# Splitting the weight marking of the edge-table pass between VectorE and ScalarE, and single-chunk trips in the fallback edge sum

A Trainium2 kernel in raw Bass, reviewed for correctness before it was run.

## The reference

~~~python
import numpy as np
import jax
import jax.numpy as jnp
def _softmax(x, axis=-1):
    return jax.nn.softmax(x, axis=axis)
def _gelu(x):
    return jax.nn.gelu(x, approximate=True)
def _silu(x):
    return jax.nn.silu(x)
def _sigmoid(x):
    return jax.nn.sigmoid(x)
def _layernorm(x, axis=-1, eps=1e-05):
    m = jnp.mean(x, axis=axis, keepdims=True)
    v = jnp.var(x, axis=axis, keepdims=True)
    return (x - m) / jnp.sqrt(v + eps)
def _scatter_add(tgt, idx, src, axis=0):
    return tgt.at[idx].add(src)
def _segment_sum(src, seg, n):
    return jax.ops.segment_sum(src, seg, n)
kernel_name = 'mk_gnn_resnorm_d4_gnn_r16_47c2c6'
def setup_inputs(seed: int=0):
    np.random.seed(seed)
    _w = jnp.asarray
    def _rec_inputs():
        import jax
        import jax.numpy as jnp
        _gk = jax.random.key(seed)
        x = -0.0002117 + 1 * jax.random.normal(jax.random.fold_in(_gk, 1), (12500, 128), jnp.float32)
        src = jax.random.randint(jax.random.fold_in(_gk, 2), (200000,), 0, 12500, jnp.int32)
        dst = jax.random.randint(jax.random.fold_in(_gk, 3), (200000,), 0, 12500, jnp.int32)
        _o = jnp.argsort(dst, stable=True)
        src = src[_o]
        dst = dst[_o]
        edge_type_8 = jax.random.randint(jax.random.fold_in(_gk, 13), (200000,), 0, 8, jnp.int32)
        edge_weight = jax.random.uniform(jax.random.fold_in(_gk, 14), (200000,), jnp.float32, 0.0, 1)
        return (x, src, dst, edge_type_8, edge_weight)
    x, src, dst, edge_type_8, edge_weight = _rec_inputs()
    def _L0_gnn_setup():
        import jax, jax.numpy as jnp
        import numpy as np
        N_NODES = 12500
        N_EDGES = 400000
        NUM_CLASS = 128
        HIDDEN = 256
        def spmm(edge_row, edge_col, edge_val, m):
            gathered = edge_val[:, None] * m[edge_col]
            return jax.ops.segment_sum(gathered, edge_row, num_segments=N_NODES)
        key = jax.random.key(seed)
        k1, k2, k3, k4, k5, k6 = jax.random.split(key, 6)
        x = jax.random.normal(k1, (N_NODES, NUM_CLASS), dtype=jnp.float32)
        edge_row = jax.random.randint(k2, (N_EDGES,), 0, N_NODES, dtype=jnp.int32)
        edge_col = jax.random.randint(k3, (N_EDGES,), 0, N_NODES, dtype=jnp.int32)
        edge_val = jax.random.uniform(k4, (N_EDGES,), dtype=jnp.float32)
        W1 = jax.random.normal(k5, (NUM_CLASS, HIDDEN), dtype=jnp.float32) / np.sqrt(NUM_CLASS)
        W2 = jax.random.normal(k6, (HIDDEN, NUM_CLASS), dtype=jnp.float32) / np.sqrt(HIDDEN)
        return {'x': x, 'edge_row': edge_row, 'edge_col': edge_col, 'edge_val': edge_val, 'W1': W1, 'W2': W2}
    _L0_gnn_all = _L0_gnn_setup()
    _L0_gnn_in = {k: v for k, v in _L0_gnn_all.items() if k in ('W1', 'W2')}
    del _L0_gnn_all
    def _L1_gnn_setup():
        import jax, jax.numpy as jnp
        import numpy as np
        N_NODES = 6250
        N_EDGES = 37500
        IN_FEAT = 128
        OUT_FEAT = 128
        NUM_RELS = 8
        NUM_BASES = 4
        key = jax.random.key(seed)
        ks = jax.random.split(key, 8)
        h = jax.random.normal(ks[0], (N_NODES, IN_FEAT), dtype=jnp.float32)
        weight = jax.random.normal(ks[1], (NUM_BASES, IN_FEAT, OUT_FEAT), dtype=jnp.float32) * (1.0 / np.sqrt(IN_FEAT))
        w_comp = jax.random.normal(ks[2], (NUM_RELS, NUM_BASES), dtype=jnp.float32) * (1.0 / np.sqrt(NUM_BASES))
        root_weight = jax.random.normal(ks[3], (IN_FEAT, OUT_FEAT), dtype=jnp.float32) * (1.0 / np.sqrt(IN_FEAT))
        bias = jnp.zeros((OUT_FEAT,), dtype=jnp.float32)
        src = jax.random.randint(ks[4], (N_EDGES,), 0, N_NODES, dtype=jnp.int32)
        dst = jax.random.randint(ks[5], (N_EDGES,), 0, N_NODES, dtype=jnp.int32)
        rel_type = jax.random.randint(ks[6], (N_EDGES,), 0, NUM_RELS, dtype=jnp.int32)
        return {'h': h, 'weight': weight, 'w_comp': w_comp, 'root_weight': root_weight, 'bias': bias, 'src': src, 'dst': dst, 'rel_type': rel_type}
    _L1_gnn_all = _L1_gnn_setup()
    _L1_gnn_in = {k: v for k, v in _L1_gnn_all.items() if k in ('weight', 'w_comp', 'root_weight', 'bias')}
    del _L1_gnn_all
    def _L2_gnn_setup():
        import jax, jax.numpy as jnp
        import numpy as np
        SQRT_C = 1.0
        EPS = 1e-15
        MAX_TANH_ARG = 15.0
        def _artanh(x):
            x = jnp.clip(x, -1.0 + 1e-07, 1.0 - 1e-07)
            return jnp.arctanh(x)
        def logmap0(x):
            norm = jnp.maximum(jnp.linalg.norm(x, axis=-1, keepdims=True), EPS)
            return _artanh(SQRT_C * norm) * x / (SQRT_C * norm)
        def expmap0(u):
            norm = jnp.maximum(jnp.linalg.norm(u, axis=-1, keepdims=True), EPS)
            t = jnp.clip(SQRT_C * norm, -MAX_TANH_ARG, MAX_TANH_ARG)
            return jnp.tanh(t) * u / (SQRT_C * norm)
        key = jax.random.key(seed)
        kx, kw, ks, kd, ke = jax.random.split(key, 5)
        N, E, D = (6250, 100000, 128)
        x = 0.03 * jax.random.normal(kx, (N, D), dtype=jnp.float32)
        W = jax.random.normal(kw, (D, D), dtype=jnp.float32) / np.sqrt(D)
        b = jnp.zeros((D,), dtype=jnp.float32)
        edge_src = jax.random.randint(ks, (E,), 0, N, dtype=jnp.int64)
        edge_dst = jax.random.randint(kd, (E,), 0, N, dtype=jnp.int64)
        edge_w = jax.random.uniform(ke, (E,), dtype=jnp.float32) / 16.0
        return {'x': x, 'W': W, 'b': b, 'edge_src': edge_src, 'edge_dst': edge_dst, 'edge_w': edge_w}
    _L2_gnn_all = _L2_gnn_setup()
    _L2_gnn_in = {k: v for k, v in _L2_gnn_all.items() if k in ('W', 'b')}
    del _L2_gnn_all
    def _L3_gnn_setup():
        import jax, jax.numpy as jnp
        import numpy as np
        N_NODES = 6250
        N_EDGES = 100000
        F_IN = 128
        HEADS = 8
        C_HEAD = 16
        NEG_SLOPE = 0.2
        key = jax.random.key(seed)
        ks = jax.random.split(key, 5)
        x = jax.random.normal(ks[0], (N_NODES, F_IN), dtype=jnp.float32)
        edge_index = jax.random.randint(ks[1], (2, N_EDGES), 0, N_NODES, dtype=jnp.int64)
        W = jax.random.normal(ks[2], (F_IN, HEADS * C_HEAD), dtype=jnp.float32) * 0.05
        att_src = jax.random.normal(ks[3], (HEADS, C_HEAD), dtype=jnp.float32) * 0.1
        att_dst = jax.random.normal(ks[4], (HEADS, C_HEAD), dtype=jnp.float32) * 0.1
        bias = jnp.zeros((HEADS * C_HEAD,), dtype=jnp.float32)
        return {'x': x, 'edge_index': edge_index, 'W': W, 'att_src': att_src, 'att_dst': att_dst, 'bias': bias}
    _L3_gnn_all = _L3_gnn_setup()
    _L3_gnn_in = {k: v for k, v in _L3_gnn_all.items() if k in ('W', 'att_src', 'att_dst', 'bias')}
    del _L3_gnn_all
    return {'x': x, 'src': src, 'dst': dst, 'edge_type_8': edge_type_8, 'edge_weight': edge_weight, 'L0_gnn_W1': _L0_gnn_in['W1'], 'L0_gnn_W2': _L0_gnn_in['W2'], 'L1_gnn_weight': _L1_gnn_in['weight'], 'L1_gnn_w_comp': _L1_gnn_in['w_comp'], 'L1_gnn_root_weight': _L1_gnn_in['root_weight'], 'L1_gnn_bias': _L1_gnn_in['bias'], 'L2_gnn_W': _L2_gnn_in['W'], 'L2_gnn_b': _L2_gnn_in['b'], 'L3_gnn_W': _L3_gnn_in['W'], 'L3_gnn_att_src': _L3_gnn_in['att_src'], 'L3_gnn_att_dst': _L3_gnn_in['att_dst'], 'L3_gnn_bias': _L3_gnn_in['bias']}
def reference(x, src, dst, edge_type_8, edge_weight, L0_gnn_W1, L0_gnn_W2, L1_gnn_weight, L1_gnn_w_comp, L1_gnn_root_weight, L1_gnn_bias, L2_gnn_W, L2_gnn_b, L3_gnn_W, L3_gnn_att_src, L3_gnn_att_dst, L3_gnn_bias):
    import jax
    import jax.numpy as jnp
    def _L0_gnn_ref(x, edge_row, edge_col, edge_val, W1, W2):
        import jax, jax.numpy as jnp
        import numpy as np
        N_NODES = 12500
        N_EDGES = 400000
        NUM_CLASS = 128
        HIDDEN = 256
        def spmm(edge_row, edge_col, edge_val, m):
            gathered = edge_val[:, None] * m[edge_col]
            return jax.ops.segment_sum(gathered, edge_row, num_segments=N_NODES)
        h = spmm(edge_row, edge_col, edge_val, x @ W1)
        h = jax.nn.relu(h)
        out = spmm(edge_row, edge_col, edge_val, h @ W2)
        return out
    def _L1_gnn_ref(h, weight, w_comp, root_weight, bias, src, dst, rel_type):
        import jax, jax.numpy as jnp
        import numpy as np
        N_NODES = 6250
        N_EDGES = 37500
        IN_FEAT = 128
        OUT_FEAT = 128
        NUM_RELS = 8
        NUM_BASES = 4
        B, I, O = weight.shape
        R = w_comp.shape[0]
        W = (w_comp @ weight.reshape(B, I * O)).reshape(R, I, O)
        proj = jnp.einsum('ni,rio->nro', h, W)
        msg = proj[src, rel_type]
        agg = jax.ops.segment_sum(msg, dst, num_segments=h.shape[0])
        out = h @ root_weight + agg + bias
        return jax.nn.relu(out)
    def _L2_gnn_ref(x, W, b, edge_src, edge_dst, edge_w):
        import jax, jax.numpy as jnp
        import numpy as np
        SQRT_C = 1.0
        EPS = 1e-15
        MAX_TANH_ARG = 15.0
        def _artanh(x):
            x = jnp.clip(x, -1.0 + 1e-07, 1.0 - 1e-07)
            return jnp.arctanh(x)
        def logmap0(x):
            norm = jnp.maximum(jnp.linalg.norm(x, axis=-1, keepdims=True), EPS)
            return _artanh(SQRT_C * norm) * x / (SQRT_C * norm)
        def expmap0(u):
            norm = jnp.maximum(jnp.linalg.norm(u, axis=-1, keepdims=True), EPS)
            t = jnp.clip(SQRT_C * norm, -MAX_TANH_ARG, MAX_TANH_ARG)
            return jnp.tanh(t) * u / (SQRT_C * norm)
        N = x.shape[0]
        h = logmap0(x)
        h = h @ W + b
        msgs = edge_w[:, None] * h[edge_src]
        h = jax.ops.segment_sum(msgs, edge_dst, num_segments=N)
        h = jax.nn.relu(h)
        h = expmap0(h)
        h = jax.nn.relu(h)
        return h
    def _L3_gnn_ref(x, edge_index, W, att_src, att_dst, bias):
        import jax, jax.numpy as jnp
        import numpy as np
        N_NODES = 6250
        N_EDGES = 100000
        F_IN = 128
        HEADS = 8
        C_HEAD = 16
        NEG_SLOPE = 0.2
        N = x.shape[0]
        H, C = att_src.shape
        xp = (x @ W).reshape(N, H, C)
        a_src = jnp.einsum('nhc,hc->nh', xp, att_src)
        a_dst = jnp.einsum('nhc,hc->nh', xp, att_dst)
        src, dst = (edge_index[0], edge_index[1])
        e = jax.nn.leaky_relu(a_src[src] + a_dst[dst], NEG_SLOPE)
        m = jax.ops.segment_max(e, dst, num_segments=N)
        m = jnp.where(jnp.isfinite(m), m, jnp.zeros_like(m))
        ex = jnp.exp(e - m[dst])
        denom = jax.ops.segment_sum(ex, dst, num_segments=N)
        alpha = ex / (denom[dst] + 1e-16)
        msg = xp[src] * alpha[:, :, None]
        out = jax.ops.segment_sum(msg, dst, num_segments=N).reshape(N, H * C)
        return out + bias
    edge_index = jnp.stack([src, dst])
    x = _layernorm(x + _L0_gnn_ref(x, src, dst, edge_weight, L0_gnn_W1, L0_gnn_W2), axis=-1)
    x = _layernorm(x + _L1_gnn_ref(x, L1_gnn_weight, L1_gnn_w_comp, L1_gnn_root_weight, L1_gnn_bias, src, dst, edge_type_8), axis=-1)
    x = _layernorm(x + _L2_gnn_ref(x, L2_gnn_W, L2_gnn_b, src, dst, edge_weight), axis=-1)
    x = _layernorm(x + _L3_gnn_ref(x, edge_index, L3_gnn_W, L3_gnn_att_src, L3_gnn_att_dst, L3_gnn_bias), axis=-1)
    return x
_drawn_inputs = setup_inputs
def setup_inputs(seed=0):
    import zlib
    import numpy as np
    out = dict(_drawn_inputs(seed))
    spreads = {'L1_gnn_bias': (0.0, 0.349), 'L2_gnn_b': (0.0, 0.468), 'L3_gnn_bias': (0.0, 0.1)}
    factors = {'L3_gnn_att_src': 3.832, 'L3_gnn_att_dst': 8.0}
    for name, (base, spread) in spreads.items():
        noise = np.random.default_rng([zlib.crc32(name.encode()), seed]).standard_normal(out[name].shape)
        drawn = base * np.exp(spread * noise) if base else spread * noise
        out[name] = jnp.asarray(drawn.astype(out[name].dtype))
    for name, factor in factors.items():
        out[name] = (out[name] * factor).astype(out[name].dtype)
    return out
~~~

## The kernel before

This version passed the check below.

Parts that the change does not touch are left out, as marked.

~~~python
import numpy as np
from contextlib import ExitStack
import concourse.bass as bass
from concourse import mybir
F32 = mybir.dt.float32
I32 = mybir.dt.int32
BF16 = mybir.dt.bfloat16
ALU = mybir.AluOpType
ACT = mybir.ActivationFunctionType
AX = mybir.AxisListType
P = 128
N = 12500
E = 200000
D = 128
HID = 256
RELS, BASES = 8, 4
HEADS, CH = 8, 16
K = 8
GE = K * P
NG = -(-E // GE)
RING = 4
assert NG % RING == 0
CHUNKS = NG * K
EB = -(-CHUNKS // P)
EC = EB * P
FULL = E // P
REST = E - FULL * P
LAST_ROW = FULL - (EB - 1) * P
WIN = P
TILES = -(-N // P)
BT = 7
BW = BT * P
NB = TILES // BT
assert NB * BT == TILES and NB % 2 == 0
TAIL = N - (TILES - 1) * P
NPAD = (TILES + 1) * P
ROW5 = D + HEADS
SW = 2 * P
SJ = 7
SG = -(-N // (SW * SJ))
AW = SG * SJ
GC = 28
HS = P // 2
JQ = (2, 2)
JP = (SJ - JQ[0], SJ - JQ[1])
QA = (0, JQ[0])
QP = JQ[0] + JQ[1]
GB = -(-(-(-E // P)) // GC)
assert GB % 4 == 0 and (GB + 1) * GC <= EC and AW * SW <= NPAD and AW <= P
CELLS = SG * GB * SJ
CT = -(-(CELLS + 2 * SJ) // P)
BC = SJ * P
PC = (JP[0] * P, JP[1] * P)
TOP = TILES * P - SW
OFF = 1.0e6
FG = 7
FB = 4
FR = GB - FG * FB
FK = 4
FN = FG * AW
FC = FN * FB
FT = -(-(FC + 2 * FB) // P)
FU = 7
FT7 = AW // FU
FA = (1, 3, 5, 6)
FM = len(FA)
FS = FG * FT7 * FM
FE = FR * GC
assert FE <= FS * FK <= EC and AW % FU == 0 and FM == 4
BIG = 1.0e30
EPS = 1e-5
NEG = 0.2
CLIP = float(np.float32(1.0 - 1e-7))
ME, DEN, STW = 0, 8, 16
AD = 32
AHEAD = 3
def gnn_kernel(nc, x, src, dst, edge_type_8, edge_weight, W1, W2, Vb, w_comp, root, bias1,
# ... lines 78 to 80 left out
    with ctx:
        def sb(name, shape, dt=F32):
            return ctx.enter_context(nc.sbuf_tensor(name, shape, dt))
        def sem(name):
            if name not in sems:
                sems[name] = ctx.enter_context(nc.semaphore(name))
            return sems[name]
        gcn_table = nc.dram_tensor("gcn_table", (NPAD, D), F32, kind="Internal").ap()
        rel_table = nc.dram_tensor("rel_table", (TILES * P * RELS, D), F32, kind="Internal").ap()
        hyp_table = nc.dram_tensor("hyp_table", (TILES * P, D), F32, kind="Internal").ap()
        att_table = nc.dram_tensor("att_table", (TILES * P, ROW5), F32, kind="Internal").ap()
        rows0 = nc.dram_tensor("rows0", (NPAD, D), F32, kind="Internal").ap()
        xparts = nc.dram_tensor("xparts", (TILES * P, 3 * D), BF16, kind="Internal").ap()
        srow = nc.dram_tensor("srow", (FT * P * P,), BF16, kind="Internal").ap()
        run_tabs = nc.dram_tensor("run_tabs", (P, 2 * FC), F32, kind="Internal").ap()
        drow = nc.dram_tensor("drow", (CT * P * P,), BF16, kind="Internal").ap()
        rows1 = nc.dram_tensor("rows1", (TILES * P, D), F32, kind="Internal").ap()
        rows2 = nc.dram_tensor("rows2", (TILES * P, D), F32, kind="Internal").ap()
        rows3 = nc.dram_tensor("rows3", (TILES * P, D), F32, kind="Internal").ap()
        acc = sb("acc", [P, NPAD])
        state = sb("state", [P, NPAD])
        ring = sb("ring", [P, RING, K, ROW5])
        idx = sb("idx", [P, RING, K], I32)
        sel = sb("sel", [P, 2, K, WIN])
        srcT = sb("srcT", [P, EC])
# ... lines 106 to 156 left out
        psum = ctx.enter_context(nc.psum_tensor("psum", [P, 8, 512], F32))
# ... lines 158 to 181 left out
        for name in ("load", "copied", "made", "fin", "dve", "pe", "act", "pool", "issued",
# ... lines 183 to 192 left out
            sem(name)
        def edges(ap, row0, n):
            return ap[row0 * P:(row0 + n) * P]
        def raw(i):
# ... lines 197 to 200 left out
        LISTS = ((RS, srcT), (R5, relT), (RD, dstT), (RW, wT), (R6, startT), (R7, lastT))
        QUARTERS = -(-EB // 4)
        with nc.Block() as block:
# ... lines 204 to 234 left out
            def _(act):
# ... lines 236 to 239 left out
                for table in (rows0, gcn_table):
                    act.dma_start(table[NPAD - P:NPAD, :], acc[:, 0:D]).then_inc(padded, 16)
                act.wait_ge(sem("load"), 12 * 16)
                act.wait_ge(sem("copied"), 26 * 16)
# ... lines 244 to 261 left out
            def _(dve):
# ... lines 263 to 296 left out
                NL = len(LISTS) * QUARTERS
# ... lines 298 to 333 left out
            def _(pe):
# ... lines 335 to 348 left out
                NL = len(LISTS) * QUARTERS
# ... lines 350 to 386 left out
        def start_rounds(positions=False, clear_acc=True):
# ... lines 388 to 404 left out
            fence()
        def gather_engines(block, table, list_T, width, more=0, between=()):
            def stage_index(n, u, act):
                act.wait_ge(sem("slot"), n + 1)
# ... lines 409 to 411 left out
            def _(pool):
# ... lines 413 to 431 left out
                for u in range(RING):
                    pool.wait_ge(sem(f"g{u}"), (NG // RING + (u < more)) * 16 * K)
                pool.dma_reset(range(sem("g0").num, sem("g3").num + 1))
            return stage_index
        def gather_pass(table, list_T, weights):
            with nc.Block() as block:
                stage_index = gather_engines(block, table, list_T, D)
# ... lines 439 to 444 left out
                def _(dve):
                    def select(n, v):
                        dve.wait_ge(sem("slot"), n + 3)
                        for k in range(K):
# ... lines 449 to 452 left out
                            else:
                                ins = nc.vector.tensor_scalar(sel[:, v, k, :], iota_row[:, :], t,
                                                              weights[:, bass.ds(n * K + k, 1)],
                                                              ALU.is_equal, ALU.mult)
                        ins.then_inc(sem("selected"), 1)
                    nc.vector.memset(sq[:, 0:1], 0.0).then_inc(sem("added"), 2)
                    select(0, 0)
# ... lines 460 to 470 left out
                def _(pe):
                    pe.sem_inc(sem("slot"), RING)
                    with pe.Fori(0, NG // RING) as it:
                        for u in range(RING):
                            n = it * RING + u
                            pe.wait_ge(sem(f"g{u}"), it * (16 * K) + 16 * K)
                            pe.wait_ge(sem("selected"), n + 1)
                            pe.wait_ge(sem("added"), n + 1)
                            for k in range(K):
# ... lines 480 to 484 left out
        def rounds_w():
            return nc.values_load(rounds[0:1, 0:1], min_val=1, max_val=TILES)
        def segment_sum(table, list_T, weights):
            start_rounds()
            with nc.Fori(0, rounds_w()):
                round_setup(WIN, False)
                gather_pass(table, list_T, weights)
        def rows_of(table, b):
            return table[bass.ds(b * BW, BW), :].rearrange("(t p) f -> p t f", p=P)
        def tiles(ap, f=D):
            return ap.rearrange("p (t f) -> p t f", f=f)
        tabS = state[:, 0:CELLS]
# ... lines 497 to 512 left out
        GA = GC * AW
# ... lines 514 to 538 left out
        FETCH = (SG * GB // 2 + 1) * QP
        fetch = state[:, NPAD - FETCH:NPAD]
        spread = tout_flat[0:GC, 0:GC * P // 2].bitcast(BF16).rearrange("p (c e) -> p c e", e=P)
        PT = 2
        PIECES = TILES // PT
# ... lines 544 to 546 left out
        def edge_tables(table):
            with nc.Block() as block:
                @block.vector
                def _(dve):
# ... lines 551 to 588 left out
                    c(nc.vector.tensor_scalar(
                        spread, iota_row[0:GC, 0:GC].unsqueeze(2).to_broadcast([GC, GC, P]),
                        iota_col[0:GC, :], None, ALU.is_equal))
                @block.tensor
                def _(pe):
# ... lines 594 to 598 left out
            CB = 10
            CNT, TAB = 3, 4
# ... lines 601 to 603 left out
            with nc.Block() as block:
                @block.vector
                def _(dve):
                    def one_hot(g, v):
                        nc.vector.tensor_tensor(
                            hots[v], srcwin[:, bass.ds(g * GC, GC)].unsqueeze(2).to_broadcast([P, GC, AW]),
                            iota_row[:, 0:AW].unsqueeze(1).to_broadcast([P, GC, AW]), ALU.is_equal
                        ).then_inc(sem("onehot"), 1)
                    dve.sem_inc(sem("prod"), 1)
                    dve.sem_inc(sem("weighed"), 1)
                    one_hot(0, 0)
                    c = Chain(dve, "dve")
                    with dve.Fori(0, GB // 2) as it:
                        c.loop(it, 8)
                        for v in range(2):
                            g = it * 2 + v
                            dve.wait_ge(sem("fcode"), g + 1)
                            dve.wait_ge(sem("weighed"), g + 1)
                            one_hot(g + 1, 1 - v)
                            dve.wait_ge(sem("ranked"), g + 3)
                            dve.wait_ge(sem("onehot"), g + 1)
                            for b in range(-(-GC // CB)):
                                c0, c1 = b * CB, min(GC, (b + 1) * CB)
                                ins = nc.vector.tensor_tensor(
                                    at_rank[:, c0:c1, :],
                                    rank_cols(c0, c1).rearrange("p (c a) -> p c a", a=AW),
                                    hots[v][:, c0:c1, :], ALU.mult)
                            ins.then_inc(sem("prod"), 1)
                            dve.wait_ge(sem("prod"), g + 2)
                            cols = bass.ds(g * GC, GC)
                            place_i = place[2].bitcast(I32)
                            shift = whole.bitcast(I32)[:, cols]
                            c(nc.vector.tensor_reduce(place[0], at_rank, axis=AX.X, op=ALU.add))
                            c(nc.vector.tensor_copy(place_i, place[0]))
                            c(nc.vector.tensor_tensor(place_i, place_i, shift, ALU.logical_shift_right))
                            c(nc.vector.tensor_scalar(place_i, place_i, 255, None, ALU.bitwise_and))
                            nc.vector.tensor_copy(rank[:, cols], place_i)
                            nc.vector.scalar_tensor_tensor(
                                out=place[1], in0=shift, scalar=float(HS // 8), in1=place_i,
                                op0=ALU.mult, op1=ALU.add).then_inc(sem("inrank"), 1)
                            dve.wait_ge(sem("tbuilt"), g + 1)
                            dve.wait_ge(sem("inrank"), g + 1)
                            nc.vector.tensor_tensor(
                                slots[v], place[1].unsqueeze(2).to_broadcast([P, GC, P]),
                                iota_row[:, :].unsqueeze(1).to_broadcast([P, GC, P]), ALU.is_equal
                            ).then_inc(sem("slotted"), 1)
                            nc.vector.tensor_tensor(
                                marked[v][:, 1, :, :], hots[v],
                                wT[:, bass.ds(g * GC, GC)].unsqueeze(2).to_broadcast([P, GC, AW]),
                                ALU.mult).then_inc(sem("weighed"), 1)
                        c.end()
                @block.gpsimd
                def _(pool):
                    def pack(g, v):
                        pool.wait_ge(sem("onehot"), g + 1)
                        pool.wait_ge(sem("ranked"), g + 1)
                        nc.gpsimd.tensor_tensor(
                            packs[v], hots[v],
                            packing[:, bass.ds(g * GC, GC)].unsqueeze(2).to_broadcast([P, GC, AW]),
                            ALU.mult).then_inc(sem("packed"), 1)
                        pool.wait_ge(sem("cntb"), g + 2)
                        nc.gpsimd.tensor_tensor(before_b[:, 1, :], counts_f, before_b[:, 0, :], ALU.subtract
                                                ).then_inc(sem("resid"), 1)
                    c = Chain(pool, "pool")
                    def piece(j, v, loaded):
                        x = piece_x[v]
                        pool.wait_ge(sem(f"xin{v}"), loaded)
                        pool.wait_ge(sem("kept0"), j * 16 + 16)
                        pool.sem_inc(sem("issued"), 1)
                        c(nc.gpsimd.tensor_copy(piece_parts[:, 0, :, :], x))
                        c(nc.gpsimd.tensor_tensor(x, x, piece_parts[:, 0, :, :], ALU.subtract))
                        pool.sem_inc(sem("issued"), 1)
                        c(nc.gpsimd.tensor_copy(piece_parts[:, 1, :, :], x))
                        nc.gpsimd.tensor_tensor(piece_parts[:, 2, :, :], x, piece_parts[:, 1, :, :],
                                                ALU.subtract).then_inc(sem("parts"), 1)
                    pool.sem_inc(sem("resid"), 1)
                    pack(0, 0)
# ... lines 681 to 692 left out
                def _(sp):
                    def load(j, v):
                        sp.wait_ge(sem("parts"), j + 1)
                        sp.dma_start(piece_x[v], table[bass.ds(j * (PT * P), PT * P), :].rearrange(
                            "(t p) f -> p t f", p=P)).then_inc(sem(f"xin{v}"), 16)
                    def keep(j):
# ... lines 699 to 718 left out
                def _(pe):
# ... lines 720 to 743 left out
                    with pe.Fori(0, GB // 2) as it:
                        for v in range(2):
                            g = it * 2 + v
                            ranks(g + 1, 1 - v)
                            pe.wait_ge(sem("slotted"), g + 1)
                            pe.wait_ge(sem("weighed"), g + 2)
                            pe.wait_ge(sem("fcode"), g + 2)
                            pe.wait_ge(sem("tsaved"), g + 1)
                            for c in range(GC):
                                last = nc.tensor.matmul(
                                    psum[:, TAB + v, 0:2 * AW].rearrange("p (v a) -> p v a", v=2),
                                    slots[v][:, c, :], marked[v][:, :, c, :],
                                    start=(c == 0), stop=(c == GC - 1))
                            last.then_inc(sem("tbuilt"), 1)
                @block.scalar
                def _(act):
                    def counts_out(g):
                        act.wait_ge(sem("counts"), g + 1)
                        nc.scalar.activation(counts_f, psum[0:GC, CNT, 0:AW], ACT.Copy)
                        nc.scalar.activation(before_b[:, 0, :], psum[0:GC, CNT, 0:AW], ACT.Copy
                                             ).then_inc(sem("cntb"), 1)
                    def codes(g, v):
                        act.wait_ge(sem("onehot"), g + 1)
                        act.wait_ge(sem("tbuilt"), g + 1)
                        for c in range(GC):
                            last = nc.scalar.activation(marked[v][:, 0, c, :], hots[v][:, c, :], ACT.Copy,
                                                        scale=code[:, bass.ds(g * GC + c, 1)])
                        last.then_inc(sem("fcode"), 1)
                    act.sem_inc(sem("tsaved"), 2)
                    act.sem_inc(sem("fcode"), 1)
                    counts_out(0)
                    codes(0, 0)
                    with act.Fori(0, GB // 2) as it:
                        for v in range(2):
                            g = it * 2 + v
                            act.wait_ge(sem("ranked"), g + 3)
                            counts_out(g + 1)
                            codes(g + 1, 1 - v)
                            act.wait_ge(sem("tbuilt"), g + 3)
                            for i, tab in ((0, tabS), (1, tabW)):
                                last = nc.scalar.activation(
                                    cells(tab)[:, :, bass.ds(g, 1), :],
                                    psum[:, TAB + v, i * AW:(i + 1) * AW].rearrange(
                                        "p (g b j) -> p g b j", b=1, j=SJ), ACT.Copy)
                            last.then_inc(sem("tsaved"), 1)
            fence()
# ... lines 790 to 799 left out
            with nc.Block() as block:
                @block.vector
                def _(dve):
# ... lines 803 to 807 left out
                    c(nc.vector.scalar_tensor_tensor(out=tabS, in0=node[:, 0:CELLS], scalar=-float(SW),
                                                     in1=tabS, op0=ALU.mult, op1=ALU.add))
                    c(nc.vector.tensor_scalar(tabS[HS:P, :], tabS[HS:P, :], float(P), None, ALU.subtract))
                    for q in range(FG):
                        for i, tab in ((0, tabS), (1, node[:, 0:CELLS])):
                            to = (near if i == 0 else ahead[:, 0:FC])[:, q * FC // FG:(q + 1) * FC // FG]
                            ins = nc.vector.tensor_copy(
                                to.rearrange("p (g j i) -> p g j i", j=SJ, i=FB),
                                cells(tab)[:, :, FR + q * FB:FR + (q + 1) * FB, :].rearrange(
                                    "p g i j -> p g j i"))
                    c(ins)
                    nc.vector.memset(near[:, FC:FT * P], 0.0).then_inc(sem("made"), 1)
                    c(nc.vector.tensor_reduce(bad[:, 2:3], rank[:, 0:GB * GC], axis=AX.X, op=ALU.max))
                    c(nc.vector.tensor_scalar(bad[:, 0:1], bad[:, 0:1], 0.0, None, ALU.is_lt))
                    c(nc.vector.tensor_scalar(bad[:, 1:2], bad[:, 1:2], float(SW - 1), None, ALU.is_gt))
                    c(nc.vector.tensor_scalar(bad[:, 2:3], bad[:, 2:3], float(HS - 1), None, ALU.is_gt))
                    c(nc.vector.tensor_tensor(bad[:, 0:1], bad[:, 0:1], bad[:, 1:2], ALU.add))
                    c(nc.vector.tensor_tensor(bad[:, 0:1], bad[:, 0:1], bad[:, 2:3], ALU.add))
                    c(nc.vector.tensor_scalar(bad[:, 3:4], bad[:, 3:4], float(WIN - 1), None, ALU.is_gt))
                    c(nc.vector.tensor_tensor(bad[:, 0:1], bad[:, 0:1], bad[:, 3:4], ALU.add))
                    nc.vector.memset(small[:, 8:9], 0.0).then_inc(sem("made"), 1)
                    dve.wait_ge(sem("pe"), 1)
                    c(nc.vector.tensor_scalar(fast[:, :], psum[:, 7, 0:1], 0.0, fast[:, :],
                                              ALU.is_equal, ALU.mult))
                    c(nc.vector.tensor_scalar(slow[:, :], fast[:, :], -1.0, 1.0, ALU.mult, ALU.add))
                    for i, most in ((0, TILES), (1, P), (2, NG)):
                        c(nc.vector.tensor_scalar(rounds[0:1, i:i + 1], slow[0:1, :], float(most - 1), 1.0,
                                                  ALU.mult, ALU.add))
                    c(nc.vector.tensor_scalar(tabW, tabW, fast[:, :], None, ALU.mult))
                    for q in range(FG):
                        to = ahead[:, FC + q * FC // FG:FC + (q + 1) * FC // FG]
                        ins = nc.vector.tensor_copy(
                            to.rearrange("p (g j i) -> p g j i", j=SJ, i=FB),
                            cells(tabW)[:, :, FR + q * FB:FR + (q + 1) * FB, :].rearrange("p g i j -> p g j i"))
                    ins.then_inc(sem("made"), 1)
                    dve.wait_ge(sem("tbuilt"), -(-(CT + FT) // 4))
                    indirect = cells(node[:, 0:CELLS])[:, :, :, min(JP):SJ]
                    c(nc.vector.tensor_tensor(
                        indirect, indirect,
                        gbase.unsqueeze(1).unsqueeze(3).to_broadcast([P, SG, GB, SJ - min(JP)]), ALU.add))
                    pairs = node[:, 0:CELLS].rearrange("p (q v j) -> p q v j", v=2, j=SJ)
                    lists = fetch[:, 0:SG * GB // 2 * QP].rearrange("p (q i) -> p q i", i=QP)
                    for v in range(2):
                        c(nc.vector.tensor_scalar(lists[:, :, QA[v]:QA[v] + JQ[v]], pairs[:, :, v, JP[v]:SJ],
# ... lines 852 to 868 left out
                def _(act):
                    for q in range(0, CT + FT, 4):
                        m = min(4, CT + FT - q)
                        act.wait_ge(sem("tbuilt"), q // 4 + 1)
                        nc.scalar.activation(rows_b[:, q * P:(q + m) * P], psum[:, q // 4 % 2, 0:m * P],
                                             ACT.Copy).then_inc(sem("tsaved"), 1)
                @block.sync
                def _(sp):
                    sp.wait_ge(sem("tsaved"), -(-(CT + FT) // 4))
                    for to, t, m in ((drow, 0, CT), (srow, CT, FT)):
                        sp.dma_start(to.rearrange("(t p s) -> p t s", p=P, s=P),
                                     rows_b[:, t * P:(t + m) * P].rearrange("p (t s) -> p t s", s=P)
                                     ).then_inc(sem("stored0"), 16)
                    sp.wait_ge(sem("made"), 4)
                    sp.dma_start(run_tabs, ahead).then_inc(sem("stored0"), 16)
                    sp.wait_ge(sem("stored0"), 48)
            fence()
        def unsorted_sum(table, from_T, to_T):
            key = small[:, 2:10]
            start_rounds()
            with nc.Fori(0, nc.values_load(rounds[0:1, 0:1], min_val=1, max_val=TILES)):
                with nc.Block() as block:
                    @block.vector
                    def _(dve):
                        c = Chain(dve, "dve")
                        c(nc.vector.tensor_copy(base_i[:, NG:NG + 1], wround[0:1, :]))
                        c(nc.vector.tensor_scalar(small[:, 1:2], fast[:, :], OFF, wround[:, :],
                                                  ALU.mult, ALU.add))
                        c(nc.vector.tensor_scalar(wround[:, :], wround[:, :], float(WIN), None, ALU.add))
                fence()
                with nc.Fori(0, nc.values_load(rounds[0:1, 2:3], min_val=1, max_val=NG)) as g:
                    with nc.Block() as block:
                        @block.scalar
                        def _(act):
                            nc.scalar.activation(idx[:, 0, :], from_T[:, bass.ds(g * K, K)], ACT.Copy
                                                 ).then_inc(sem("staged"), 1)
                        @block.gpsimd
                        def _(pool):
                            pool.wait_ge(sem("staged"), 1)
                            for k in range(K):
                                pool.indirect_dma_start(
                                    out=ring[:, 0, k, 0:D], out_offset=None, in_=table,
                                    in_offset=bass.IndirectOffsetOnAxis(ap=idx[:, 0, k:k + 1], axis=0)
                                ).then_inc(sem("g0"), 16)
                            pool.wait_ge(sem("g0"), 16 * K)
                            pool.dma_reset(range(sem("g0").num, sem("g0").num + 1))
                        @block.vector
                        def _(dve):
                            c = Chain(dve, "dve")
                            c(nc.vector.tensor_scalar(key, to_T[:, bass.ds(g * K, K)], small[:, 1:2], None,
                                                      ALU.subtract))
                            for k in range(K):
                                ins = nc.vector.tensor_scalar(sel[:, 0, k, :], iota_row[:, :], key[:, k:k + 1],
                                                              wT[:, bass.ds(g * K + k, 1)],
                                                              ALU.is_equal, ALU.mult)
                            ins.then_inc(sem("selected"), 1)
                            b = dve.value_load(base_i[0:1, NG:NG + 1], min_val=0, max_val=N)
                            dve.wait_ge(sem("summed"), 1)
                            win = acc[:, bass.ds(b, WIN)]
                            c(nc.vector.tensor_tensor(win, win, psum[:, 0, 0:WIN], ALU.add))
                        @block.tensor
                        def _(pe):
                            pe.wait_ge(sem("g0"), 16 * K)
                            pe.wait_ge(sem("selected"), 1)
                            for k in range(K):
                                last = nc.tensor.matmul(psum[:, 0, 0:WIN], ring[:, 0, k, 0:D],
                                                        sel[:, 0, k, :], start=(k == 0), stop=(k == K - 1))
                            last.then_inc(sem("summed"), 1)
                    fence()
        after[0] = 2 * CELLS
        picks = [in_state(SJ * P).rearrange("p (j d) -> p j d", d=P) for _ in range(4)]
        got = [in_state(PC[u % 2]) for u in range(4)]
        assert after[0] <= NPAD - FETCH
        wanted = [sel_flat[:, u * (BC // 2):u * (BC // 2) + PC[u % 2] // 2].bitcast(BF16) for u in range(4)]
        def in_ring(words):
            at, ring_at[0] = ring_at[0], ring_at[0] + words
            assert ring_at[0] <= RING * K * ROW5
            return ring_flat[:, at:at + words]
        ring_at = [0]
        xwin = [in_ring(3 * D).bitcast(BF16).rearrange("p (t i f) -> p t i f", t=2, i=3) for _ in range(4)]
        reach = [in_ring(PC[v]).bitcast(BF16).rearrange("p (t e) -> p t e", t=2) for v in range(2)]
        zeros_b = in_ring(256).bitcast(BF16)
        fetched = [in_ring(JQ[u % 2] * D).rearrange("p (q f) -> p q f", f=D) for u in range(4)]
        SUMS = SJ * SW
        def cell_pass(table):
            sums = [psum[:, 2 * h:2 * h + 2, :].rearrange("p b c -> p (b c)")[:, 0:BC] for h in range(2)]
            rowsP = [psum[:, 4 + 2 * v:6 + 2 * v, :].rearrange("p b c -> p (b c)")[:, 0:PC[v]]
                     for v in range(2)]
            LAST = SG * GB
            IT = GB // 4
            with nc.Block() as block:
                @block.sync
                def _(sp):
                    def load(n, b, u):
                        at = sp.value_load(gbase_i[0:1, bass.ds(b, 1)], min_val=0, max_val=TOP)
                        sp.wait_ge(sem("gat"), n + 1)
                        sp.dma_start(xwin[u].rearrange("p t i f -> p t (i f)"),
# ... lines 966 to 980 left out
                def _(pool):
                    with pool.Fori(0, SG) as sg:
                        with pool.Fori(0, IT) as it:
                            for u in range(4):
# ... lines 985 to 989 left out
                                for q in range(JQ[u % 2]):
                                    pool.indirect_dma_start(
                                        out=fetched[u][:, q, :], out_offset=None, in_=table,
                                        in_offset=bass.IndirectOffsetOnAxis(ap=idx[:, u, q:q + 1], axis=0)
                                    ).then_inc(sem(f"g{u}"), 16)
                    for u in range(4):
# ... lines 996 to 1131 left out
        def forward_setup():
# ... lines 1133 to 1163 left out
            fence()
        def forward_pass(table):
            forward_setup()
            sums = psum[:, 0:2, :].rearrange("p b c -> p (b c)")
# ... lines 1168 to 1176 left out
            with nc.Block() as block:
# ... lines 1178 to 1213 left out
                def _(dve):
# ... lines 1215 to 1230 left out
                    def select(n, j):
                        dve.wait_ge(sem("natsum"), n + 2)
                        for k in range(FK):
                            ins = nc.vector.tensor_scalar(
                                nat_sel[j][:, k, :], iota_row[:, :], dstrel[:, bass.ds(n * FK + k, 1)],
                                wT[:, bass.ds(n * FK + k, 1)], ALU.is_equal, ALU.mult)
                        ins.then_inc(sem("selected"), 1)
                    def add_before(n, j):
                        b = dve.value_load(base_i[0:1, bass.ds(n, 1)], min_val=0, max_val=N)
# ... lines 1240 to 1295 left out
                def _(pe):
# ... lines 1297 to 1320 left out
                    def in_order(n, j, landed):
                        pe.wait_ge(sem("selected"), n + 1)
                        pe.wait_ge(sem("added"), n + 1)
                        pe.wait_ge(sem(f"g{j}"), landed)
# ... lines 1325 to 1462 left out
        def residual_norm(kind, res, store):
            with nc.Block() as block:
                @block.sync
                def _(sp):
                    sp.sem_inc(sem("stored0"), 16)
                    def load(b, u):
                        sp.wait_ge(sem("summed"), b + 1)
                        sp.dma_start(tiles(xblk[:, u, :]), rows_of(res, b)).then_inc(sem(f"xin{u}"), 16)
                    def keep(b):
# ... lines 1472 to 1522 left out
                if kind != "hyp":
                    @block.tensor
                    def _(pe):
                        pe.sem_inc(sem("rowsT"), 2)
                        with pe.Fori(0, NB // 2) as it:
                            for u in range(2):
                                b = it * 2 + u
                                pe.wait_ge(sem("staged"), b + 1)
                                pe.wait_ge(sem("summed"), b + 1)
                                for t in range(BT):
                                    to = pblk(u)[:, t * P:(t + 1) * P]
# ... lines 1534 to 1546 left out
                def _(dve):
# ... lines 1548 to 1550 left out
                    def sums_and_spread(it, u):
# ... lines 1552 to 1568 left out
                        if kind == "att":
# ... lines 1570 to 1580 left out
                            nc.vector.tensor_tensor(
                                tiles(blk), tiles(blk),
                                bias3_s[:, :].unsqueeze(1).to_broadcast([P, BT, D]), ALU.add
                            ).then_inc(sem("summed"), 1)
                        else:
                            nc.vector.memset(small[:, 8:9], 0.0).then_inc(sem("summed"), 1)
                        dve.wait_ge(sem("summed"), b + 3)
                        dve.sem_inc(sem("issued"), 1)
                        for t in range(BT):
# ... lines 1590 to 1595 left out
                    def normalise(it, u):
# ... lines 1597 to 1604 left out
                        c(ins)
                        nc.vector.memset(small[:, 9:10], 0.0).then_inc(sem("normed"), 1)
                    def one(it, u, more):
                        if u == 0:
# ... lines 1609 to 1823 left out
        def relu_rows():
            with nc.Block() as block:
# ... lines 1826 to 1834 left out
                def _(pe):
                    pe.sem_inc(sem("rowsT"), 2)
                    with pe.Fori(0, NB // 2) as it:
                        for u in range(2):
                            b = it * 2 + u
                            pe.wait_ge(sem("staged"), b + 1)
                            pe.wait_ge(sem("summed"), b + 1)
                            for t in range(BT):
                                last = nc.tensor.transpose(pblk(u)[:, t * P:(t + 1) * P],
# ... lines 1844 to 1846 left out
                def _(dve):
                    dve.sem_inc(sem("summed"), 2)
                    with dve.Fori(0, NB // 2) as it:
                        for u in range(2):
                            b = it * 2 + u
                            dve.wait_ge(sem("rowsT"), b + 3)
                            nc.vector.tensor_scalar(acc[:, bass.ds(b * BW, BW)], pblk(u), 0.0, None, ALU.max
                                                    ).then_inc(sem("summed"), 1)
            fence()
        def row_factor(kind):
            with nc.Block() as block:
                @block.vector
                def _(dve):
# ... lines 1860 to 1869 left out
                    c(nc.vector.tensor_scalar(n, n, 1e-30, None, ALU.max))
                    nc.vector.memset(small[:, 8:9], 0.0).then_inc(sem("var"), 1)
                    dve.wait_ge(sem("sdev"), 1)
                    if kind == "log":
# ... lines 1874 to 1882 left out
                        c(nc.vector.tensor_tensor(y, y, z, ALU.mult))
                        nc.vector.memset(small[:, 8:9], 0.0).then_inc(sem("var"), 1)
                        dve.wait_ge(sem("sdev"), 2)
                        c(nc.vector.reciprocal(z, n))
# ... lines 1887 to 1893 left out
                    else:
                        c(nc.vector.tensor_scalar(y, n, 15.0, None, ALU.min))
                        c(nc.vector.reciprocal(z, n))
                        nc.vector.memset(small[:, 8:9], 0.0).then_inc(sem("var"), 1)
                        dve.wait_ge(sem("sdev"), 2)
                        c(nc.vector.tensor_tensor(f, y, z, ALU.mult))
# ... lines 1900 to 1943 left out
        def attention_pass():
            T_BANK, N_BANK, S_BANK, A_BANK, X_BANK, O_BANK, Y_BANK = 0, 1, 2, 4, 5, 6, 7
# ... lines 1946 to 1956 left out
            yS = psum[0:STW, Y_BANK, P:2 * P]
            def heads(ap):
                return ap.rearrange("p (k h) -> p k h", h=HEADS)
            with nc.Block() as block:
# ... lines 1961 to 1963 left out
                def _(act):
# ... lines 1965 to 1983 left out
                    def sel_narrow(n, u):
                        act.wait_ge(sem("selected"), n + 1)
                        if not isinstance(n, int) or n > 0:
                            act.wait_ge(sem("nodemax"), n)
# ... lines 1988 to 2014 left out
                    with act.Fori(0, NG // RING) as it:
                        at = [base_of(it * RING), base_of(it * RING + 1)]
                        for u in range(RING):
                            n = it * RING + u
                            at.append(base_of(n + 2))
                            act.wait_ge(sem("below"), n + 1)
                            nc.scalar.activation(scale, below, ACT.Exp).then_inc(sem("fac"), 1)
                            starts_out(n + 2)
                            stage_index(n + RING, u, act)
# ... lines 2024 to 2039 left out
                def _(dve):
                    c = Chain(dve, "dve")
                    def select(n, u):
                        dve.wait_ge(sem("slot"), n + 1)
                        for k in range(K):
                            ins = nc.vector.tensor_scalar(sel_of[u][:, k, :], iota_row[:, :],
                                                          dstrel[:, bass.ds(n * K + k, 1)], None,
                                                          ALU.is_equal)
                        ins.then_inc(sem("selected"), 1)
                    def scan(n):
                        dve.wait_ge(sem("bstage"), n + 1)
# ... lines 2051 to 2309 left out
LAYERS = 4
NAMES = ("x", "src", "dst", "edge_type_8", "edge_weight", "L0_gnn_W1", "L0_gnn_W2", "L1_gnn_weight",
         "L1_gnn_w_comp", "L1_gnn_root_weight", "L1_gnn_bias", "L2_gnn_W", "L2_gnn_b", "L3_gnn_W",
         "L3_gnn_att_src", "L3_gnn_att_dst", "L3_gnn_bias")
def kernel(**inputs):
# ... lines 2315 to 2318 left out
    for name in NAMES:
        a = np.ascontiguousarray(inputs[name])
        arrays["in_" + name] = a
        args.append(nc.dram_tensor("in_" + name, a.shape, mybir.dt.from_np(a.dtype),
                                   kind="ExternalInput").ap())
    out = nc.dram_tensor("out", (N, D), F32, kind="ExternalOutput").ap()
# ... lines 2325 to 2327 left out
~~~

## The change

In `edge_tables`, the product of the one-hot columns with the edge weights was done wholly on VectorE. The change gives the first `GW` = 14 of 28 chunk columns to ScalarE as scaled copies and leaves the other half on VectorE, to balance the two engines. In `unsorted_sum`, each loop trip now handles one chunk of 128 edges instead of `K` = 8. The single dummy trip taken when the fast path is valid then costs one gather and one matmul instead of eight.

~~~diff
--- before.py
+++ after.py
@@ -39,8 +39,9 @@
 SJ = 7
 SG = -(-N // (SW * SJ))
 AW = SG * SJ
 GC = 28
+GW = GC // 2
 HS = P // 2
 JQ = (2, 2)
 JP = (SJ - JQ[0], SJ - JQ[1])
 QA = (0, JQ[0])
@@ -647,11 +648,11 @@
                                 slots[v], place[1].unsqueeze(2).to_broadcast([P, GC, P]),
                                 iota_row[:, :].unsqueeze(1).to_broadcast([P, GC, P]), ALU.is_equal
                             ).then_inc(sem("slotted"), 1)
                             nc.vector.tensor_tensor(
-                                marked[v][:, 1, :, :], hots[v],
-                                wT[:, bass.ds(g * GC, GC)].unsqueeze(2).to_broadcast([P, GC, AW]),
-                                ALU.mult).then_inc(sem("weighed"), 1)
+                                marked[v][:, 1, GW:GC, :], hots[v][:, GW:GC, :],
+                                wT[:, bass.ds(g * GC + GW, GC - GW)].unsqueeze(2).to_broadcast(
+                                    [P, GC - GW, AW]), ALU.mult).then_inc(sem("weighed"), 1)
                         c.end()
                 @block.gpsimd
                 def _(pool):
                     def pack(g, v):
@@ -767,8 +768,11 @@
                         act.wait_ge(sem("tbuilt"), g + 1)
                         for c in range(GC):
                             last = nc.scalar.activation(marked[v][:, 0, c, :], hots[v][:, c, :], ACT.Copy,
                                                         scale=code[:, bass.ds(g * GC + c, 1)])
+                        for c in range(GW):
+                            last = nc.scalar.activation(marked[v][:, 1, c, :], hots[v][:, c, :], ACT.Copy,
+                                                        scale=wT[:, bass.ds(g * GC + c, 1)])
                         last.then_inc(sem("fcode"), 1)
                     act.sem_inc(sem("tsaved"), 2)
                     act.sem_inc(sem("fcode"), 1)
                     counts_out(0)
@@ -829,9 +833,9 @@
                     dve.wait_ge(sem("pe"), 1)
                     c(nc.vector.tensor_scalar(fast[:, :], psum[:, 7, 0:1], 0.0, fast[:, :],
                                               ALU.is_equal, ALU.mult))
                     c(nc.vector.tensor_scalar(slow[:, :], fast[:, :], -1.0, 1.0, ALU.mult, ALU.add))
-                    for i, most in ((0, TILES), (1, P), (2, NG)):
+                    for i, most in ((0, TILES), (1, P), (2, CHUNKS)):
                         c(nc.vector.tensor_scalar(rounds[0:1, i:i + 1], slow[0:1, :], float(most - 1), 1.0,
                                                   ALU.mult, ALU.add))
                     c(nc.vector.tensor_scalar(tabW, tabW, fast[:, :], None, ALU.mult))
                     for q in range(FG):
@@ -883,9 +887,9 @@
                     sp.dma_start(run_tabs, ahead).then_inc(sem("stored0"), 16)
                     sp.wait_ge(sem("stored0"), 48)
             fence()
         def unsorted_sum(table, from_T, to_T):
-            key = small[:, 2:10]
+            key = small[:, 2:3]
             start_rounds()
             with nc.Fori(0, nc.values_load(rounds[0:1, 0:1], min_val=1, max_val=TILES)):
                 with nc.Block() as block:
                     @block.vector
@@ -895,46 +899,40 @@
                         c(nc.vector.tensor_scalar(small[:, 1:2], fast[:, :], OFF, wround[:, :],
                                                   ALU.mult, ALU.add))
                         c(nc.vector.tensor_scalar(wround[:, :], wround[:, :], float(WIN), None, ALU.add))
                 fence()
-                with nc.Fori(0, nc.values_load(rounds[0:1, 2:3], min_val=1, max_val=NG)) as g:
+                with nc.Fori(0, nc.values_load(rounds[0:1, 2:3], min_val=1, max_val=CHUNKS)) as e:
                     with nc.Block() as block:
                         @block.scalar
                         def _(act):
-                            nc.scalar.activation(idx[:, 0, :], from_T[:, bass.ds(g * K, K)], ACT.Copy
+                            nc.scalar.activation(idx[:, 0, 0:1], from_T[:, bass.ds(e, 1)], ACT.Copy
                                                  ).then_inc(sem("staged"), 1)
                         @block.gpsimd
                         def _(pool):
                             pool.wait_ge(sem("staged"), 1)
-                            for k in range(K):
-                                pool.indirect_dma_start(
-                                    out=ring[:, 0, k, 0:D], out_offset=None, in_=table,
-                                    in_offset=bass.IndirectOffsetOnAxis(ap=idx[:, 0, k:k + 1], axis=0)
-                                ).then_inc(sem("g0"), 16)
-                            pool.wait_ge(sem("g0"), 16 * K)
+                            pool.indirect_dma_start(
+                                out=ring[:, 0, 0, 0:D], out_offset=None, in_=table,
+                                in_offset=bass.IndirectOffsetOnAxis(ap=idx[:, 0, 0:1], axis=0)
+                            ).then_inc(sem("g0"), 16)
+                            pool.wait_ge(sem("g0"), 16)
                             pool.dma_reset(range(sem("g0").num, sem("g0").num + 1))
                         @block.vector
                         def _(dve):
                             c = Chain(dve, "dve")
-                            c(nc.vector.tensor_scalar(key, to_T[:, bass.ds(g * K, K)], small[:, 1:2], None,
-                                                      ALU.subtract))
-                            for k in range(K):
-                                ins = nc.vector.tensor_scalar(sel[:, 0, k, :], iota_row[:, :], key[:, k:k + 1],
-                                                              wT[:, bass.ds(g * K + k, 1)],
-                                                              ALU.is_equal, ALU.mult)
-                            ins.then_inc(sem("selected"), 1)
+                            c(nc.vector.tensor_scalar(key, to_T[:, bass.ds(e, 1)], small[:, 1:2], None, ALU.subtract))
+                            nc.vector.tensor_scalar(sel[:, 0, 0, :], iota_row[:, :], key,
+                                                    wT[:, bass.ds(e, 1)], ALU.is_equal, ALU.mult
+                                                    ).then_inc(sem("selected"), 1)
                             b = dve.value_load(base_i[0:1, NG:NG + 1], min_val=0, max_val=N)
                             dve.wait_ge(sem("summed"), 1)
                             win = acc[:, bass.ds(b, WIN)]
                             c(nc.vector.tensor_tensor(win, win, psum[:, 0, 0:WIN], ALU.add))
                         @block.tensor
                         def _(pe):
-                            pe.wait_ge(sem("g0"), 16 * K)
+                            pe.wait_ge(sem("g0"), 16)
                             pe.wait_ge(sem("selected"), 1)
-                            for k in range(K):
-                                last = nc.tensor.matmul(psum[:, 0, 0:WIN], ring[:, 0, k, 0:D],
-                                                        sel[:, 0, k, :], start=(k == 0), stop=(k == K - 1))
-                            last.then_inc(sem("summed"), 1)
+                            nc.tensor.matmul(psum[:, 0, 0:WIN], ring[:, 0, 0, 0:D], sel[:, 0, 0, :],
+                                             start=True, stop=True).then_inc(sem("summed"), 1)
                     fence()
         after[0] = 2 * CELLS
         picks = [in_state(SJ * P).rearrange("p (j d) -> p j d", d=P) for _ in range(4)]
         got = [in_state(PC[u % 2]) for u in range(4)]
~~~

## The check

The check is the build for the chip, then a run in the instruction-level simulator with its race detector on. The run must end, and the outputs must be finite and agree with the reference within bounds. The ways it can end:

A. it passes
B. a data race: two accesses to the same memory (SBUF, PSUM or DRAM) that nothing orders, a PSUM bank conflict among them
C. a semaphore race: a wait that different increments can meet, or an increment or clear that is not ordered with a wait and can change what the wait sees
D. deadlock or hang: instructions wait on each other for ever, whether the build finds the cycle, the simulator stops, or the run times out
E. NaN or inf turns up in an output or on the way
F. wrong values: finite, but they differ from the reference by more than the check allows
G. a read of memory that was never written or still holds another tile's data, or an access out of bounds
H. the build refuses the kernel: no space, an operand or instruction that the hardware rules do not allow, or a check of the builder such as low-precision accumulation
I. the chip stops the program with an error

## The review, before the run

**Who writes `marked[v][:, 1]`.** VectorE now writes `[GW:GC]`, columns 14 to 27. ScalarE writes columns 0 to 13 inside `codes`. The ranges are disjoint and together cover all 28 columns the table matmuls read through `marked[v][:, :, c, :]`.

**Ordering with PE.** `last` is rebound in the new loop, so `fcode` rises only on the final weight copy, after the code copies in ScalarE's queue. With `act.sem_inc(sem("fcode"), 1)`, `codes(g)` brings `fcode` to g+2. PE waits `fcode` >= g+2 for the ScalarE part and `weighed` >= g+2 for the VectorE part. `weighed` also starts at 1, so both halves are covered.

**Write after read on `marked[v]`.** ScalarE saves table g after `tbuilt` >= g+3, so `tbuilt` starts at 2. `codes(g, v)` waits `tbuilt` >= g+1, which means the matmuls of g-2, the last readers of this half, are done. VectorE holds the same wait before its part.

**`hots` reuse.** `one_hot(g + 1, 1 - v)` overwrites the hots of g-1 after `fcode` >= g+1, reached only when `codes(g-1)` has ended, new reads included. `weighed` >= g+1 closes VectorE's own read. No new wait was added, so there is no new cycle.

**Extra prefetch read of `wT`.** VectorE read `wT` only for g up to 55, columns below 1568. `codes(g + 1, ...)` runs to g = 56, so ScalarE reads columns 1568 to 1581. `EC` is 13 × 128 = 1664, so this is in bounds.

Whether those pad columns were written rests on the setup, which is not shown. `wT` is built in `LISTS` beside `srcT` and `dstT`, by quarters over all `EB` blocks. VectorE already read its pad columns 1563 to 1567. The resulting `marked[0]` for g = 56 is never used by a matmul. This place deserves the least trust.

**Numerics.** The Trainium skill's ScalarE page gives func(scale · in + bias) with fp32 arithmetic. A Copy of a one-hot value scaled by a per-partition weight gives the product VectorE gave. The same operand form is already used with `code`.

**`unsorted_sum` counts.** One gather adds 16 to `g0`, and Pool and PE both wait for 16. `staged`, `selected` and `summed` each rise once and are waited at 1, as before. `fence()` still ends every trip, keeping `ring`, `sel`, `idx` and bank 0 from overlapping between trips. `dma_reset` keeps its place after Pool's wait, and its relation to PE's wait has the old form.

**`unsorted_sum` indices.** `rounds[2]` becomes slow·(1568−1)+1, matching `max_val=CHUNKS`. `bass.ds(e, 1)` reaches column 1567, which is inside `EC`. Slow mode visits the same 1568 chunks, one at a time; the sum only changes its grouping. In fast mode there is one trip, `OFF` is added to the subtracted base, no key matches, and zeros are added to `acc`.

**`unsorted_sum` operands.** `key` is `small[:, 2:3]`, and `small[:, 1:2]` is untouched. The Chain wait stands between writing `key` and using it as a pointer scalar. The matmul has `start=True, stop=True`, so `psum[:, 0, 0:WIN]` is overwritten each trip and then added to `win` after `summed`.

**Buffers now written less.** `ring[:, 0, 1:8]`, `sel[:, 0, 1:8]` and `idx[:, 0, 1:8]` are no longer filled here. The visible later users, such as `fetched`, `wanted` and `idx[:, u, q:q+1]`, are staging areas for their own passes. Nothing visible relies on leftovers. Some of their writers are not shown, so a small uninitialised-read risk stays.

**Run time.** Slow mode would take eight times the trips, 98 × 1568. The drawn random graph should take the fast path, where the work falls.

Chances: A 90%, B 2%, C 1%, D 2%, E 1%, F 1%, G 2%, H 1%, I 0%.

Forecast: A.

## The result

The version passed the check. It also gave the right result on a Trainium2 chip.

## Which parts matter

Each of these was run through the same check:

- the change without its part at lines 651 to 771 (from `marked[v][:, 1, :, :], hots[v],`) of the kernel before: passed the check

## Why

**Both halves of `marked[v]` are ordered before the matmuls.** In `codes`, the new loop rebinds `last`, so `last.then_inc(sem("fcode"), 1)` sits on the final weight copy, column 13. With `act.sem_inc(sem("fcode"), 1)`, `codes(g)` leaves `fcode` at g+2, the value PE asks for in `pe.wait_ge(sem("fcode"), g + 2)`. VectorE's columns 14 to 27 are covered by `pe.wait_ge(sem("weighed"), g + 2)`.

A small slip would have removed this cover. Had the increment stayed on the last `code` copy, ahead of the new loop, the wait on `fcode` would not have ordered PE's reads of `marked[v][:, 1, 0:14]` after ScalarE's writes. Whether another wait, such as one inside `ranks(g + 1, 1 - v)`, would have ordered them indirectly is not shown. That variant was not run.

**Reuse of `hots` was already guarded.** ScalarE now reads `hots[v]` a second time. VectorE overwrites the other half with `one_hot(g + 1, 1 - v)`, whose previous contents belong to g-1. Before that it waits on `dve.wait_ge(sem("fcode"), g + 1)`, the value `codes(g-1)` leaves. Both loops of `codes` precede that increment, so the wait covers the new reads too. VectorE's own read is closed by `dve.wait_ge(sem("weighed"), g + 1)`.

**Reuse of `marked` was already guarded.** `codes(g, v)` waits for `tbuilt` >= g+1. The save of table g waits for g+3, which implies a start at 2, so g+1 means the matmuls up to g-2 have finished. Those were the last readers of this half. The new writes stand behind the same wait, and no new wait was added, so no new cycle can arise.

**The prefetch stays in range.** The last call is `codes(56, 0)`. It reads `wT` columns 1568 to 1581, below `EC` = 1664. Its product goes to `marked[0]`, and no matmul of this loop reads that product, since the loop ends at g = 55.

**Values.** `hots` holds 0 or 1, so either engine's product is the weight or zero. Whether the two engines round alike at the store is not shown here; the outputs agreed within the check's bounds.

**The fallback sum was scaled down consistently.** One gather raises `g0` by 16, and both Pool and PE wait for 16. Had either kept `16 * K`, it would have waited for 128 with 16 available and stopped there (not run). The trip count and its limit both became `CHUNKS` = 1568. Leaving `rounds[2]` at `NG` would have visited 196 single chunks in slow mode and dropped the rest (not run). With `start=True, stop=True`, bank 0 is overwritten on each trip, and `fence()` separates the trips.

**What the runs say.** The full change passed. The change without its part at lines 651 to 771, the engine split, also passed, so the fallback rewrite stands without the split. No run has the split alone.

**What is not settled.** Nothing shown says which path the run took. If it took the fast one, `unsorted_sum` ran one trip whose keys match nothing, and the 1568-trip accumulation was not exercised. Nor do the printed lines show where the `wT` columns from 1568 on are written. A NaN there would reach only the entries that `codes(56, 0)` writes, which no matmul of this loop reads. The check lists a NaN on the way and a read of unwritten memory as failures, so the pass suggests that these columns had been written.

## On a chip

The result states that this version was also right on a Trainium2 chip, which covers the scaled ScalarE copies for these inputs. The Trainium skill's page on ScalarE activation LUTs says copy is present in every table set, so the added copies need no function from another set. Nothing shown says that the slow branch of the edge sum ran on the chip.

## The review in hindsight

The forecast was right. The deciding step was "`last` is rebound in the new loop, so `fcode` rises only on the final weight copy", followed by the check that `one_hot` waits for `fcode` >= g+1. Together they close two new hazards of the split: PE reading too early, and VectorE overwriting `hots` too early.

The prefetch was worked out with real numbers, 1568 to 1581 against 1664, and the review saw that g = 56 feeds no matmul. That makes the contents of those columns harmless to the tables, though reading them unwritten could still have failed the check, the risk the review named.

One place is softer than it reads. "The drawn random graph should take the fast path" is an expectation, not something the printed lines prove. The review did check slow mode's trip count and indices separately, so the forecast did not rest on this alone for correctness; it did rest on it for run time.

## What to carry to other kernels

When part of a product moves to another engine, check that the semaphore the consumer already waits on now fires after the last moved instruction. Check also that the wait guarding reuse of the source covers the new reader. When a loop's batch shrinks, follow the batch size through every place it appears: gather increments, all waits on them, trip count, loop limit, slice widths and the matmul start and stop flags. A pass on inputs that may take only the dummy trip says little about the full loop.
